# A six-phase image network with scan, attention and expert layers

A Trainium2 kernel in raw Bass, and a series of changes to it. Each change is traced through the code, then its result is given.

The kernel keeps the activations of four images in one SBUF tensor `X` and lets six phases update it in place. Each phase makes a `Core` with one `Queue` per engine; Python calls record operations and the producers they wait for, and nothing is issued until `finish` plays the queues. `count` numbers only the operations that some wait has marked `used`, and each engine's semaphore in a phase counts those, while DMAs have semaphores of their own. Most phases cut an image into six chunks of 384 columns and interleave the chunks as generators, with matmuls into PSUM, VectorE and ScalarE steps and a residual add into `X`. At the end of a phase every queue waits for the last operation of every queue and for all its DMAs before the buffers are released.

## The inputs

The reference program's inputs, by name, type and shape:

~~~text
x: float32 [4, 128, 48, 48]
L0_conv_ln1_g: float32 [128]
L0_conv_ln1_b: float32 [128]
L0_conv_in_proj_w: float32 [512, 128]
L0_conv_conv_w: float32 [256, 1, 3, 3]
L0_conv_conv_b: float32 [256]
L0_conv_x_proj_w: float32 [4, 40, 256]
L0_conv_dt_w: float32 [4, 256, 8]
L0_conv_dt_b: float32 [4, 256]
L0_conv_A_logs: float32 [4, 256, 16]
L0_conv_Ds: float32 [4, 256]
L0_conv_outn_g: float32 [256]
L0_conv_outn_b: float32 [256]
L0_conv_out_proj_w: float32 [128, 256]
L1_conv_w_off: float32 [27, 128, 3, 3]
L1_conv_b_off: float32 [27]
L1_conv_weight: float32 [128, 128, 3, 3]
L1_conv_gamma: float32 [128]
L1_conv_beta: float32 [128]
L1_conv_run_mean: float32 [128]
L1_conv_run_var: float32 [128]
L2_attn_tok_W: float32 [128, 128]
L2_attn_tok_b: float32 [128]
L2_attn_ln1_g: float32 [8, 128]
L2_attn_ln1_b: float32 [8, 128]
L2_attn_Wq: float32 [8, 128, 128]
L2_attn_bq: float32 [8, 128]
L2_attn_Wk: float32 [8, 128, 128]
L2_attn_bk: float32 [8, 128]
L2_attn_Wv: float32 [8, 128, 128]
L2_attn_bv: float32 [8, 128]
L2_attn_Wo: float32 [8, 128, 128]
L2_attn_bo: float32 [8, 128]
L2_attn_ln2_g: float32 [8, 128]
L2_attn_ln2_b: float32 [8, 128]
L2_attn_W1: float32 [8, 128, 512]
L2_attn_b1: float32 [8, 512]
L2_attn_W2: float32 [8, 512, 128]
L2_attn_b2: float32 [8, 128]
L2_attn_proj: float32 [8, 44, 16]
L2_attn_enc_lin_W: float32 [128, 10]
L2_attn_enc_lin_b: float32 [10]
L2_attn_dec_lin_W: float32 [10, 128]
L2_attn_dec_lin_b: float32 [128]
L2_ffn_gate_w: float32 [64, 128]
L2_ffn_gate_b: float32 [64]
L2_ffn_weight1: float32 [64, 129, 512]
L2_ffn_weight2: float32 [64, 513, 128]
L3_attn_qkv_w: float32 [384, 128]
L3_attn_qkv_b: float32 [384]
L3_attn_out_w: float32 [128, 128]
L3_attn_out_b: float32 [128]
L3_ffn_gate_w: float32 [64, 128]
L3_ffn_gate_b: float32 [64]
L3_ffn_weight1: float32 [64, 129, 512]
L3_ffn_weight2: float32 [64, 513, 128]
~~~

## The kernel

This version passes the check below. Parts that the changes do not touch are left out, as marked.

~~~python
import numpy as np
import concourse.bass as bass
from concourse import mybir
from contextlib import ExitStack
F32 = mybir.dt.float32
BF16 = mybir.dt.bfloat16
I32 = mybir.dt.int32
U32 = mybir.dt.uint32
ALU = mybir.AluOpType
ACT = mybir.ActivationFunctionType
AX = mybir.AxisListType
B, C, HH, WW = 4, 128, 48, 48
L = HH * WW
T = B * L
CH = 384
class Op:
    def __init__(self, q):
        self.q, self.used, self.value, self.sem = q, False, 0, None
class Dma:
    def __init__(self, sem, value):
        self.sem, self.value, self.used = sem, value, True
class Queue:
    def __init__(self, core, name):
        self.core, self.name, self.items, self.last = core, name, [], None
    def wait(self, *producers):
        for p in producers:
            if p is None:
                continue
            if isinstance(p, (list, tuple)):
                self.wait(*p)
                continue
            p.used = True
            self.items.append((None, p))
    def __call__(self, fn, *producers):
        self.wait(*producers)
        op = Op(self)
        self.items.append((fn, op))
        self.last = op
        return op
    def tables(self, name):
        self.items.append((lambda e: e.preload_act_table_set(name), Op(self)))
    def dma(self, sem, out, in_, *producers, **kw):
        self.wait(*producers)
        sem.count += 16
        d = Dma(sem.handle, sem.count)
        self.items.append((lambda e: e.dma_start(out, in_, **kw), d))
        return d
    def gather(self, sem, out, table, idx, *producers):
        self.wait(*producers)
        sem.count += 16
        d = Dma(sem.handle, sem.count)
        self.items.append((lambda e: e.indirect_dma_start(
            out=out, out_offset=None, in_=table,
            in_offset=bass.IndirectOffsetOnAxis(ap=idx, axis=0)), d))
        return d
    def count(self):
        n = 0
        for fn, op in self.items:
            if fn is not None and isinstance(op, Op) and op.used:
                n += 1
                op.value = n
        return n
    def play(self, eng, sem):
        seen = {}
        for fn, op in self.items:
            if fn is None:
                if seen.get(op.sem.num, 0) < op.value:
                    eng.wait_ge(op.sem, op.value)
# ... lines 69 to 76 left out
    def __init__(self, handle):
        self.handle, self.count = handle, 0
class Core:
    def __init__(self, nc, name, shared):
        self.nc, self.name, self.shared = nc, name, shared
        self.ctx = ExitStack()
        self.pe, self.v, self.s, self.g, self.sy = (Queue(self, n) for n in ("pe", "v", "s", "g", "sy"))
        self.queues = [self.pe, self.v, self.s, self.g, self.sy]
        self.dmas = []
    def sb(self, name, shape, dt=F32):
        return self.ctx.enter_context(self.nc.sbuf_tensor(f"{self.name}_{name}", shape, dt))
    def ps(self, name, shape, dt=F32):
        return self.ctx.enter_context(self.nc.psum_tensor(f"{self.name}_{name}", shape, dt))
    def dsem(self, name):
        d = DmaSem(self.shared.enter_context(self.nc.semaphore(f"{self.name}_{name}")))
        self.dmas.append(d)
        return d
    def finish(self):
        ends = [q.last for q in self.queues if q.last is not None]
        ends += [Dma(d.handle, d.count) for d in self.dmas if d.count]
        for q in self.queues:
            q.wait(*ends)
        sems = []
        for q in self.queues:
            q.count()
            s = self.shared.enter_context(self.nc.semaphore(f"{self.name}_{q.name}"))
            sems.append(s)
            for fn, op in q.items:
                if fn is not None and isinstance(op, Op):
                    op.sem = s
        with self.nc.Block() as block:
            for q, s, deco in zip(self.queues, sems,
                                  (block.tensor, block.vector, block.scalar, block.gpsimd, block.sync)):
                def body(eng, q=q, s=s):
                    q.play(eng, s)
                deco(body)
        self.ctx.close()
def mm(pe, out, lhsT, rhs, start, stop, *producers):
    return pe(lambda e: e.matmul(out, lhsT, rhs, start=start, stop=stop, skip_group_check=True), *producers)
def layer0(nc, sems, A, X, K):
    k = Core(nc, "a", sems)
    pe, v, s, g, sy = k.pe, k.v, k.s, k.g, k.sy
    CS = 768
    N = 16
# ... lines 121 to 137 left out
    XC = k.sb("XC", [128, 2, 2, L])
    Y = k.sb("Y", [128, 2, 2, L])
# ... lines 140 to 145 left out
    H = dBu
    hC = k.sb("hC", [128, 2, CS])
    carry = k.sb("carry", [128, 2, N])
    t1 = k.sb("t1", [128, CH])
    t2 = k.sb("t2", [128, 2, CH])
    t3 = k.sb("t3", [128, 2, CH])
    sp = k.sb("sp", [128, 4, CH])
    t4 = k.sb("t4", [128, CH])
    pY = k.ps("pY", [128, 2 * CS])
    pB = k.ps("pB", [128, 2, 1024])
    pM = k.ps("pM", [128, 1, 512])
    for b in range(B):
        sy.dma(lx, X[:, b * L:(b + 1) * L], A["x"][b])
    cl = None
    for dst, src in ((w_in[:, :], A["a_in"]), (w_x[:, :, :, :], A["a_x"]), (w_dt[:, :, :], A["a_dt"]),
                     (col[:, :], A["a_col"]), (w_o[:, :, :], A["a_o"]), (al[:, :, :, :], A["a_al"]),
                     (sel0[:, :], A["sel0"])):
        cl = s.dma(load, dst, src)
    xl = Dma(lx.handle, lx.count)
    s.tables("natural_log_exp_and_others")
    ea = s(lambda e: e.activation(al[:, :, :, :], al[:, :, :, :], ACT.Exp), cl)
    ea = v(lambda e: e.tensor_scalar(al[:, :, :, :], al[:, :, :, :], -1.0, None, ALU.mult), ea)
    cd = []
    for h in range(2):
        for t in range(9):
            cd.append(v(lambda e, h=h, t=t: e.tensor_scalar(cdiag[:, h, t, :], K["ident"], convw[:, h, t:t + 1],
                                                            None, ALU.mult), cl))
    selr = v(lambda e: e.tensor_copy(sel[:, :], sel0[:, :]), cl)
    dsr = None
    for h in range(2):
        dsr = v(lambda e, h=h: e.tensor_reduce(dsum[:, h:h + 1], Ds[:, h, :], AX.X, ALU.add), cl)
    zp = g(lambda e: e.memset(xpad[:, :, :], 0.0))
    free = [None, None]
    turn = [0]
    def slot():
        i = 0
        turn[0] += 1
        return i, pM[:, i, :]
    def ln_rows(src, n, srcs, mat, sq, cen, scale_ops):
        i, p = slot()
        for j in range(n):
            m = mm(pe, p[:, 0:CH], mat, src(j), j == 0, j == n - 1, srcs, free[i])
        cs_ = []
        for j in range(n):
            c = v(lambda e, j=j, p=p: e.tensor_tensor(cen(j), src(j), p[:, 0:CH], ALU.subtract), m, scale_ops)
            cs_.append(c)
        free[i] = cs_[-1]
        qs = []
        for j in range(n):
            qs.append(s(lambda e, j=j: e.activation(sq(j), cen(j), ACT.Square), cs_[j]))
        i, p = slot()
        for j in range(n):
            m = mm(pe, p[:, 0:CH], mat, sq(j), j == 0, j == n - 1, qs[j], free[i])
        r = s(lambda e: e.activation(t1[:, :], p[:, 0:CH], ACT.Ln, bias=K["eps5"]), m, scale_ops)
        free[i] = r
        return s(lambda e: e.activation(t1[:, :], t1[:, :], ACT.Exp, scale=-0.5), r)
    state = {"t1": None, "t4": None, "t2": None, "t3": None, "xpad": None, "xc": [None, None], "y": [None, None], "sp": None}
    def ln_x(b, c):
        col0 = b * L + c * CH
        src = X[:, col0:col0 + CH]
        r = ln_rows(lambda j: src, 1, [xl, state["x"]], K["j128"], lambda j: t2[:, 1, :], lambda j: t2[:, 0, :],
                    [state["t2"], state["t1"]])
        r = v(lambda e: e.tensor_tensor(t2[:, 0, :], t2[:, 0, :], t1[:, :], ALU.mult), r)
        state["t1"] = r
        r = v(lambda e: e.tensor_scalar(t2[:, 0, :], t2[:, 0, :], lng, lnb, ALU.mult, ALU.add), r)
        return r
    state["x"] = None
    def silu(out, pin, bias, *producers):
        if bias is None:
            a = s(lambda e: e.activation(out, pin, ACT.Exp, scale=-1.0), *producers)
        else:
# ... lines 217 to 219 left out
        a = v(lambda e: e.reciprocal(out, out), a)
        if bias is None:
            a = v(lambda e: e.tensor_tensor(out, pin, out, ALU.mult), a)
        else:
# ... lines 224 to 226 left out
    def front(b):
        bb = b % 2
        for h in range(2):
            last = []
            for c in range(6):
                r = ln_x(b, c)
                yield
                i, p = slot()
                m = mm(pe, p[:, 0:CH], w_in[:, h * 128:h * 128 + 128], t2[:, 0, :], True, True, r, free[i])
                state["t2"] = m
                o = s(lambda e, c=c, p=p: e.activation(xpad[:, 1 + 8 * c:9 + 8 * c, 1:49],
                                                       p[:, 0:CH].rearrange("p (a b) -> p a b", b=48), ACT.Copy),
# ... lines 239 to 246 left out
                    m = mm(pe, p[:, 0:CH].rearrange("p (a b) -> p a b", b=48), cdiag[:, h, t, :],
                           xpad[:, 8 * c + dy:8 * c + dy + 8, dx:dx + 48], t == 0, t == 8,
                           last, cd, free[i])
                o, f = silu(XC[:, bb, h, c * CH:(c + 1) * CH], p[:, 0:CH], convb[:, h, :], m, state["xcfree"][bb])
                free[i] = f
                q = v(lambda e, c=c, h=h: e.tensor_scalar(Y[:, bb, h, c * CH:(c + 1) * CH],
                                                          XC[:, bb, h, c * CH:(c + 1) * CH], dsum[:, h:h + 1], None,
                                                          ALU.mult), o, dsr, state["yfree"][bb])
                yield
            state["xpad"] = m
            state["xc"][bb] = o
            state["y"][bb] = q
    state["xcfree"] = [None, None]
    state["yfree"] = [None, None]
    def back(b):
        bb = b % 2
        for c in range(6):
            cc = slice(c * CH, (c + 1) * CH)
            r = ln_rows(lambda j, cc=cc: Y[:, bb, j, cc], 2, [state["ydone"][bb]], K["j256"], lambda j: t2[:, j, :],
                        lambda j: t3[:, j, :], [state["t2"], state["t3"], state["t1"]])
            yield
            ys = []
            for j in range(2):
                q = v(lambda e, j=j: e.tensor_tensor(t3[:, j, :], t3[:, j, :], t1[:, :], ALU.mult), r)
                ys.append(v(lambda e, j=j: e.tensor_scalar(t3[:, j, :], t3[:, j, :], og[:, j, :], ob[:, j, :],
                                                           ALU.mult, ALU.add), q))
                state["t1"] = q
            yield
            state["t2"] = r
            r = ln_x(b, c)
            yield
            zz = []
            for j in range(2):
                i, p = slot()
                m = mm(pe, p[:, 0:CH], w_in[:, 256 + j * 128:384 + j * 128], t2[:, 0, :], True, True, r, free[i])
                z, f = silu(t4[:, :], p[:, 0:CH], None, m, zz[-1:] or state["t4"])
                free[i] = f
                zz.append(v(lambda e, j=j: e.tensor_tensor(t3[:, j, :], t3[:, j, :], t4[:, :], ALU.mult),
                            z, ys[j]))
            state["t2"] = m
            state["t4"] = zz[-1]
            yield
            i, p = slot()
            for j in range(2):
                m = mm(pe, p[:, 0:CH], w_o[:, j, :], t3[:, j, :], j == 0, j == 1, zz[j], free[i])
            state["t3"] = m
            xs = X[:, b * L + c * CH:b * L + (c + 1) * CH]
            o = v(lambda e, p=p, xs=xs: e.tensor_tensor(xs, xs, p[:, 0:CH], ALU.add), m)
            free[i] = o
            yield
        state["yfree"][bb] = o
    state["ydone"] = [None, None]
    def view(t, o, ck):
        if o == 0:
# ... lines 301 to 366 left out
    SEG = ((0, 512), (512, 768)), ((0, 256), (256, 768))
    units = []
    for b in range(B):
        for o in range(2):
            for d in range(2):
                for ck in ((0, 1, 2) if d == 0 else (2, 1, 0)):
                    units.append((b, o, d, ck, len(units) % 2))
    import itertools
    for _ in front(0):
        pass
# ... lines 377 to 386 left out
    def unit(ui, u):
# ... lines 388 to 416 left out
        for n in range(N):
            for part in range(2):
# ... lines 419 to 421 left out
                if part == 0:
                    mB = m
                    if pend is not None:
                        yacc(n - 1, pend, yev)
                else:
# ... lines 427 to 471 left out
        if o == 1 and d == 1 and ck == 0:
            state["ydone"][bb] = evs
            for _ in bg:
                pass
# ... lines 476 to 487 left out
def layer1(nc, sems, A, X, K):
    k = Core(nc, "b", sems)
    pe, v, s, g, sy = k.pe, k.v, k.s, k.g, k.sy
    NT = L // 128
    ident = K["ident"]
    tab = [nc.dram_tensor(f"b_tab{b}", (49 * 49, 512), F32, kind="Internal").ap() for b in range(B)]
# ... lines 494 to 502 left out
    TT = k.sb("TT", [48, 48, 128])
# ... lines 504 to 506 left out
    S = k.sb("S", [128, 2, 9, 128])
# ... lines 508 to 659 left out
def run_tasks(tasks, threads):
    tasks = list(tasks)
    live = [None] * len(threads)
    while tasks or any(live):
        for n, th in enumerate(threads):
            if live[n] is None and tasks:
                live[n] = tasks.pop(0)(th)
            if live[n] is not None:
                try:
                    next(live[n])
                except StopIteration:
                    live[n] = None
# ... lines 672 to 693 left out
def layer2a(nc, sems, A, X, K):
    k = Core(nc, "c", sems)
    pe, v, s, g, sy = k.pe, k.v, k.s, k.g, k.sy
    NH, M, EPS, RATIO = 8, 44, 1e-4, 44 ** -0.5
    NF = NH * M
    FC = ((0, 128), (128, 256), (256, 352))
    ident = K["ident"]
    scr = nc.dram_tensor("c_scr", (B, 128, L), F32, kind="Internal").ap()
# ... lines 702 to 712 left out
    W = k.sb("W", [128, 2, 4 * 128 + 512 + 512 + NF + 12])
    bv = k.sb("bv", [1, 2, 128])
    KF = k.sb("KF", [128, 18, NF])
    V = k.sb("V", [128, 18, 129])
    Q = k.sb("Q", [128, 2, L])
    U = k.sb("U", [128, 1, L])
    ctx = k.sb("ctx", [128, 2, 2, 3, 128])
    MX = k.sb("MX", [128, 18, 8])
# ... lines 721 to 729 left out
    for dst, src in ((decb[:, :], A["c_decb"]), (sincos[:, :, :], A["c_sc"]), (rot[:, :], A["c_rot"]), (maskc[:, :, :], A["c_mask"]),
                     (d8[:, :], A["c_d8"]), (misc[:, :], A["c_misc"]), (dec[:, :], A["c_dec"])):
        cl = s.dma(cl_s, dst, src)
    for b in range(B):
        sc = sy.dma(sc_s, scr[b], X[:, b * L:(b + 1) * L])
    on = v(lambda e: e.memset(ones[:, :], 1.0))
    on = v(lambda e: e.memset(V[:, :, 128:129], 1.0))
    ctxz = v(lambda e: e.memset(ks[:, :], 0.0))
    wl = [None, None]
    def load_w(i, *producers):
        sy.dma(wl_s[i % 2], bv[:, i % 2, :], A["c_bv"][i:i + 1], *producers)
        d = sy.dma(wl_s[i % 2], W[:, i % 2, :], A["c_W"][i])
        p = W[:, i % 2, 1536:1536 + NF]
        wl[i % 2] = g(lambda e: e.tensor_scalar(p, p, 0.5, None, ALU.mult), d)
    def wsl(i, a, n):
        return W[:, i % 2, a:a + n]
    def wcol(i, n):
        return W[:, i % 2, 1536 + NF + n:1536 + NF + n + 1]
# ... lines 748 to 751 left out
    def xs(b, c):
        return X[:, b * L + c * CH:b * L + (c + 1) * CH]
    def tok(b, c):
        def task(th):
            yield from ln_chunk(k, K, th, xs(b, c), th.t[0][:, :], th.t[1][:, :], cl, th.done)
            m = mm(pe, th.pa[:, 0:CH], misc[:, 0:128], th.t[0][:, :], True, True, th.op)
            n = c % 3
            pd = sy.dma(pe_s[n], th.t[2][:, :], A["c_pe"][:, c * CH:(c + 1) * CH], th.done, pdone[n])
            yield
            x = xs(b, c)
            r = v(lambda e: e.scalar_tensor_tensor(out=x, in0=th.pa[:, 0:CH], scalar=misc[:, 138:139],
                                                   in1=th.t[2][:, :], op0=ALU.add, op1=ALU.add), m, pd, sc)
            th.done = xr[b][c] = pdone[n] = r
        return task
    pdone = [None] * 3
    def task_a(n, c):
        i, b = n // B, n % B
        def task(th):
            t0, t1, t2 = (th.t[j][:, :] for j in range(3))
            sm = small[id(th)]
            yield from ln_chunk(k, K, th, xs(b, c), t0, t1, xr[b][c], th.done, wl[i % 2],
                                affine=(wcol(i, 0), wcol(i, 1)), out=t2)
            u = th.op
            pa, pb = th.pa[:, 0:CH], th.pb[:, 0:CH]
            for t in range(3):
                mm(pe, th.pa[:, t * 128:(t + 1) * 128], t2[:, t * 128:(t + 1) * 128], wsl(i, 256, 128),
                   True, False, u)
                m = mm(pe, th.pa[:, t * 128:(t + 1) * 128], ones[0:1, :], bv[:, i % 2, :], False, True, on)
            vv = s(lambda e: e.activation(V[:, 3 * c:3 * c + 3, 0:128],
                                          th.pa[:, 0:CH].rearrange("p (t n) -> p t n", t=3), ACT.Copy),
                   m, kfree[0])
            yield
            for w, dst, bias in ((1, 0, 3), (0, 1, 2)):
                qd = Q[:, n % 2, c * CH:(c + 1) * CH]
                m = mm(pe, pb, wsl(i, w * 128, 128), t2, True, True, u, th.op)
                a = s(lambda e, bias=bias: e.activation(t0, pb, ACT.Identity, bias=wcol(i, bias)), m)
                yield
# ... lines 789 to 818 left out
    def task_m(n):
        i, b = n // B, n % B
        def task(th):
            while any((n, c) not in akd for c in range(6)):
                yield
            deps = [akd[n, c] for c in range(6)]
            r = v(lambda e: e.tensor_reduce(mx2[:, :], MX[:, :, :].rearrange("p t h -> p h t"), AX.X, ALU.max), deps)
            m = pe(lambda e: e.transpose(pM[0:8, 0:128], mx2[:, :], ident), r, cfree[0], cfree[1])
            yield
            r = v(lambda e: e.tensor_reduce(mxs[:, 8:9], pM[0:8, 0:128], AX.X, ALU.max), m)
            r = v(lambda e: e.tensor_scalar(mxs[:, 0:8], ident[0:8, 0:8], mxs[:, 8:9], None, ALU.mult), r)
            m = mm(pe, pM[:, 0:8], ones[:, :], mxs[:, 0:8], True, True, r)
            yield
            mb = v(lambda e: e.tensor_copy(mxb[:, :], pM[:, 0:8]), m)
            for c in range(6):
                kf = KF[:, 3 * c:3 * c + 3, :]
                kh = kf.rearrange("p t (h m) -> p t h m", h=NH)
                r = v(lambda e, kh=kh: e.tensor_tensor(
                    kh, kh, mxb[:, :].unsqueeze(1).unsqueeze(3).broadcast_to([128, 3, NH, M]), ALU.subtract), mb)
                r = s(lambda e, kf=kf: e.activation(kf, kf, ACT.Exp), r)
                r = g(lambda e, kf=kf: e.tensor_scalar(kf, kf, EPS, RATIO, ALU.add, ALU.mult), r)
                yield
                for t in range(3 * c, 3 * c + 3):
                    for f, (a0, a1) in enumerate(FC):
                        m = mm(pe, pC[0:a1 - a0, f * 129:(f + 1) * 129], KF[:, t, a0:a1], V[:, t, :],
                               t == 0 and f == 0, t == 17, r, on)
                yield
            kfree[0] = m
            cc = ctx[:, n % 2, :, :, :]
            r = v(lambda e: e.tensor_tensor(cc[0:96, 0, 2, :], pC[0:96, 258:386], maskc[0:96, 2, :], ALU.mult),
                  m, cl, cfree[n % 2], ctxz)
            for f in range(2):
                r = v(lambda e, f=f: e.tensor_tensor(cc[:, 0, f, :], pC[:, f * 129:f * 129 + 128], maskc[:, f, :],
                                                     ALU.mult), m, cl)
            r2 = v(lambda e: e.tensor_copy(ks[:, 0:2], pC[:, 0:258].rearrange("p (f n) -> p f n", n=129)[:, :, 128]), m)
            r2 = v(lambda e: e.tensor_copy(ks[0:96, 2:3], pC[0:96, 386:387]), r2)
            yield
            for f, (a0, a1) in enumerate(FC):
                z = a1 - a0
                r = v(lambda e, f=f, z=z: e.tensor_scalar(cc[0:z, 1, f, :], maskc[0:z, f, :], ks[0:z, f:f + 1], None,
                                                          ALU.mult), r2, r)
            cfree[0] = cfree[1] = None
            mdone[n] = r
        return task
    def task_b(n, c):
        i, b = n // B, n % B
        def task(th):
            while n not in mdone:
                yield
            t0, t1 = th.t[0][:, :], th.t[1][:, :]
            QF = th.t[3][:, :].rearrange("p (t f) -> p t f", t=3)
            QT = th.t[4][:, :].rearrange("p (f t) -> p f t", f=3)
# ... lines 871 to 922 left out
            yield
            yield from ln_chunk(k, K, th, x, t0, t1, r, affine=(wcol(i, 5), wcol(i, 6)),
                                out=U[:, 0, c * CH:(c + 1) * CH])
            bdone[n, c] = th.op
            th.done = th.op
        return task
    def task_c(n, c):
        i, b = n // B, n % B
        def task(th):
            while any((n, cc) not in bdone for cc in range(6)):
                yield
            G = th.t[3][:, :], th.t[4][:, :]
            gt = [G[0][:, 0:CH], G[0][:, CH:2 * CH], G[1][:, 0:CH], G[1][:, CH:2 * CH]]
            u = U[:, 0, c * CH:(c + 1) * CH]
            fs = [th.done, th.done]
            gs = []
            for j in range(4):
                pp = (th.pa, th.pb)[j % 2]
                m = mm(pe, pp[:, 0:CH], wsl(i, 512 + j * 128, 128), u, True, True, bdone[n, c], fs[j % 2], th.done)
                r = s(lambda e, pp=pp, j=j: e.activation(gt[j], pp[:, 0:CH], ACT.Gelu, bias=wcol(i, 8 + j)),
                      m, [bdone[n, cc] for cc in range(6)])
                fs[j % 2] = r
                gs.append(r)
                if j % 2:
                    yield
            for j in range(4):
                m = mm(pe, th.pa[:, 0:CH], wsl(i, 1024 + j * 128, 128), gt[j], j == 0, j == 3, gs[j], fs[0])
            x = xs(b, c)
            r = v(lambda e: e.scalar_tensor_tensor(out=x, in0=th.pa[:, 0:CH], scalar=wcol(i, 7), in1=x, op0=ALU.add,
                                                   op1=ALU.add), m)
            yield
            if i == 3:
                m = mm(pe, th.pb[0:10, 0:CH], misc[:, 128:138], x, True, True, r, fs[1])
                r = s(lambda e: e.activation(th.t[0][0:10, :], th.pb[0:10, 0:CH], ACT.Gelu, bias=misc[0:10, 139:140]),
                      m)
                m = mm(pe, th.pa[:, 0:CH], dec[:, 0:128], th.t[0][0:10, :], True, True, r)
                yield
                r = s(lambda e: e.activation(x, th.pa[:, 0:CH], ACT.Identity, bias=decb[:, :]), m, r)
            xr[b][c] = th.done = r
            ufree[0] = r
        return task
    s.tables("natural_log_exp_and_others")
    load_w(0)
    load_w(1)
    run_tasks([tok(b, c) for b in range(B) for c in range(6)], threads)
    STEPS = 8 * B
    run_tasks([task_a(0, c) for c in range(6)] + [task_m(0)], threads)
    for n in range(STEPS):
        i = n // B
        if n % B == 0 and 1 <= i and i + 1 < 8:
            load_w(i + 1, pe.last, v.last, s.last, g.last)
        ts = []
        for c in range(6):
            ts.append(task_b(n, c))
            if n + 1 < STEPS:
                ts.append(task_a(n + 1, c))
        if n + 1 < STEPS:
            ts.append(task_m(n + 1))
        run_tasks(ts, threads)
        run_tasks([task_c(n, c) for c in range(6)], threads)
        s.tables("natural_log_exp_and_others")
    def fin(b, c):
        def task(th):
            nn = c % 3
            d = sy.dma(pe_s[nn], th.t[0][:, :], scr[b][:, c * CH:(c + 1) * CH], th.done, pdone[nn], sc)
            x = xs(b, c)
            r = s(lambda e: e.activation(x, x, ACT.Tanh), xr[b][c])
            yield
            r = v(lambda e: e.tensor_tensor(x, x, th.t[0][:, :], ALU.add), r, d)
            th.done = pdone[nn] = r
        return task
    run_tasks([fin(b, c) for b in range(B) for c in range(6)], threads)
    k.finish()
def experts(nc, sems, A, X, K, name):
    k = Core(nc, name, sems)
    pe, v, s, g, sy = k.pe, k.v, k.s, k.g, k.sy
    E, GE, NB = 64, 4, 3
    ident = K["ident"]
    w1d, w2d = A[f"{name}_w1"], A[f"{name}_w2"]
# ... lines 1002 to 1007 left out
    XT = k.sb("XT", [128, 72, 128])
    LG = k.sb("LG", [128, 2, L])
    R = k.sb("R", [128, L])
    P = k.sb("P", [128, 2, L])
    PT = k.sb("PT", [128, 2, 18, 128])
# ... lines 1013 to 1015 left out
    H = k.sb("H", [128, 2, GE * 16])
    O = k.sb("O", [128, 4, E])
    OE = k.sb("OE", [128, 2, 128])
# ... lines 1019 to 1022 left out
    for dst, src in ((gw[:, :], A[f"{name}_g"]), (b1r[:, :], w1d[:, 128, :]), (b2r[:, :], w2d[:, 512, :])):
        cl = s.dma(load, dst, src)
    s.tables("natural_log_exp_and_others")
    wfree = [None] * NB
    wd = {}
    def fetch(n):
        i = n % NB
        for e0 in range(GE):
            ex = n * GE + e0
            sy.dma(wsem[i], W1[:, i, e0, :], w1d[ex, 0:128, :], wfree[i])
            wd[n] = sy.dma(wsem[i], W2[:, i, e0, :, :].rearrange("p j o -> p (j o)"),
                           w2d[ex, 0:512, :].rearrange("(p j) o -> p (j o)", j=4))
    for n in range(NB):
# ... lines 1036 to 1042 left out
    def norm(b, c):
        def task(th):
            b2, pr = b % 2, b // 2
            x = X[:, b * L + c * CH:b * L + (c + 1) * CH]
            t0, t1 = th.t[0][:, :], th.t[1][:, :]
            yield from ln_chunk(k, K, th, x, t0, t1, th.done)
            r = th.op
            p = th.pa[64 * b2:64 * b2 + 64, 0:CH]
            m = mm(pe, p, gw[:, 0:E], t0, True, True, r, cl)
            r2 = s(lambda e: e.activation(LG[64 * b2:64 * b2 + 64, pr, c * CH:(c + 1) * CH], p, ACT.Identity,
                                          bias=gw[64 * b2:64 * b2 + 64, E:E + 1]), m)
            yield
            for t in range(3):
                m = pe(lambda e, t=t: e.transpose(th.pb[:, t * 128:(t + 1) * 128], t0[:, t * 128:(t + 1) * 128],
                                                  ident), r)
            r = v(lambda e: e.tensor_copy(XT[:, b * 18 + 3 * c:b * 18 + 3 * c + 3, :],
                                          th.pb[:, 0:CH].rearrange("p (t n) -> p t n", t=3)), m, r2)
            th.done = r
            ends[pr] += [r2, r]
# ... lines 1062 to 1065 left out
        def task(th):
            while len(ends[pr]) < 24:
                yield
            lg = LG[:, pr, :]
            mx, nm, sm = st[:, pr, 0:8], st[:, pr, 8:9], st[:, pr, 9:10]
            r = v(lambda e: e.max(mx, lg), ends[pr])
            r2 = v(lambda e: e.tensor_scalar(nm, st[:, pr, 0:1], -1.0, None, ALU.mult), r)
            ex = s(lambda e: e.activation(P[:, pr, :], lg, ACT.Exp, bias=nm, accum_out=sm), r2)
            r = v(lambda e: e.match_replace(R[:, :], mx, lg, -3.0e38), r, xf[1])
            yield
            r = v(lambda e: e.tensor_tensor(R[:, :], R[:, :], lg, ALU.not_equal), r)
            r2 = v(lambda e: e.reciprocal(st[:, pr, 10:11], sm), ex)
            r = v(lambda e: e.scalar_tensor_tensor(out=P[:, pr, :], in0=R[:, :], scalar=st[:, pr, 10:11],
                                                   in1=P[:, pr, :], op0=ALU.mult, op1=ALU.mult), r, r2)
            xf[1] = r
            pr_ = r
            yield
            fs = [th.done, th.done]
            outs = []
            for q in range(0, 18, 4):
                z = min(4, 18 - q)
                pp = (th.pa, th.pb)[q // 4 % 2]
                for t in range(z):
                    m = pe(lambda e, pp=pp, t=t, q=q: e.transpose(
                        pp[:, t * 128:(t + 1) * 128], P[:, pr, (q + t) * 128:(q + t + 1) * 128], ident),
                        pr_, fs[q // 4 % 2])
                r = s(lambda e, pp=pp, q=q, z=z: e.activation(
                    PT[:, pr, q:q + z, :], pp[:, 0:z * 128].rearrange("p (t n) -> p t n", n=128), ACT.Copy), m)
                fs[q // 4 % 2] = r
                outs.append(r)
                yield
            for b2 in range(2):
                b = 2 * pr + b2
                for t in range(18):
                    m = mm(pe, th.pa[:, b2 * E:(b2 + 1) * E], XT[:, b * 18 + t, :], PT[:, pr, t, b2 * E:(b2 + 1) * E],
                           t == 0, t == 17, outs)
                yield
            r = v(lambda e: e.tensor_copy(pool[:, :, 2 * pr:2 * pr + 2],
                                          th.pa[:, 0:2 * E].rearrange("p (b e) -> p e b", b=2)), m)
            th.done = r
            pool_r.append(r)
# ... lines 1107 to 1113 left out
    NG = E // GE
# ... lines 1115 to 1165 left out
    k.finish()
def experts2(nc, sems, A, X, K):
    experts(nc, sems, A, X, K, "d")
def experts3(nc, sems, A, X, K):
    experts(nc, sems, A, X, K, "f")
def attention(nc, sems, A, X, K):
    k = Core(nc, "e", sems)
    pe, v, s, g, sy = k.pe, k.v, k.s, k.g, k.sy
    SCALE = float(1.0 / np.sqrt(32))
    NT = L // 128
    ident = K["ident"]
    load = k.dsem("load")
    w = k.sb("w", [128, 384 + 128 + 4])
    bvr = k.sb("bvr", [1, 256])
    cm = k.sb("cm", [128, 128])
    QK = k.sb("QK", [128, B, 2, L])
    V = k.sb("V", [128, B, NT, 128])
    P = k.sb("P", [128, 2, L])
    T = k.sb("T", [128, 3, 512])
    sm = k.sb("sm", [128, 2, 4, 3])
    On = k.sb("On", [128, 2, 128])
    OT = k.sb("OT", [128, 2, 128])
    for dst, src in ((w[:, :], A["e_w"]), (bvr[:, :], A["e_bv"]), (cm[:, :], A["e_cm"])):
        cl = s.dma(load, dst, src)
    s.tables("natural_log_exp_and_others")
    pctx = ExitStack()
    outer, k.ctx = k.ctx, pctx
    threads = [Thread(k, n, (CH, CH)) for n in range(3)]
    k.ctx = outer
    def qkv(b, c):
        def task(th):
            cs = slice(c * CH, (c + 1) * CH)
            x = X[:, b * L + c * CH:b * L + (c + 1) * CH]
            t0, t1 = th.t[0][:, :], th.t[1][:, :]
            yield from ln_chunk(k, K, th, x, t0, t1, th.done)
            r = th.op
            m = mm(pe, th.pa[:, 0:CH], w[:, 0:128], t0, True, True, r, cl)
            r1 = s(lambda e: e.activation(QK[:, b, 0, cs], th.pa[:, 0:CH], ACT.Identity, bias=w[:, 512:513]), m)
            m = mm(pe, th.pb[:, 0:CH], w[:, 128:256], t0, True, True, r, cl)
            r2 = v(lambda e: e.tensor_scalar(QK[:, b, 1, cs], th.pb[:, 0:CH], w[:, 513:514], None, ALU.add), m)
            yield
            for t in range(3):
                mm(pe, th.pa[:, t * 128:(t + 1) * 128], t0[:, t * 128:(t + 1) * 128], w[:, 256:384], True, False, r1)
                m = mm(pe, th.pa[:, t * 128:(t + 1) * 128], bvr[:, 128:256], bvr[:, 0:128], False, True)
            r = s(lambda e: e.activation(V[:, b, 3 * c:3 * c + 3, :],
                                         th.pa[:, 0:CH].rearrange("p (t n) -> p t n", t=3), ACT.Copy), m, r2)
            th.done = r
        return task
    run_tasks([qkv(b, c) for b in range(B) for c in range(6)], threads)
    dones = [th.done for th in threads]
    pctx.close()
    pS = k.ps("pS", [128, 2560])
    pT = k.ps("pT", [128, 2, 512])
    pO = k.ps("pO", [128, 512])
    tfree = [None] * 3
    ptf = [dones, dones]
    sfree = dones
    pfree = [None, None]
    ofree = dones
    ofr = [None, None]
    nb = 0
    prev = None
    smf = [None, None]
    def front(it):
        nonlocal sfree
        n, b, i, h = it
        nk = (i + 1) * 128
        hs = slice(32 * h, 32 * h + 32)
        q = QK[hs, b, 0, i * 128:nk]
        for a0 in range(0, nk, 512):
            a1 = min(a0 + 512, nk)
            m = mm(pe, pS[:, a0:a1], q, QK[hs, b, 1, a0:a1], True, a1 < nk, sfree, dones)
        m = mm(pe, pS[:, nk - 128:nk], ident, cm[:, :], False, True, cl)
        y = sm[:, n // 4 % 2, h, :]
        r = v(lambda e, nk=nk, y=y: e.tensor_reduce(y[:, 0:1], pS[:, 0:nk], AX.X, ALU.max), m, smf[n // 4 % 2])
        r = v(lambda e, y=y: e.tensor_scalar(y[:, 1:2], y[:, 0:1], -SCALE, None, ALU.mult), r)
        ex = s(lambda e, nk=nk, y=y, n=n: e.activation(P[:, n % 2, 0:nk], pS[:, 0:nk], ACT.Exp, bias=y[:, 1:2],
                                                      scale=SCALE, accum_out=y[:, 2:3]), r, pfree[n % 2])
        sfree = ex
        return ex
    def back(it, ex):
        nonlocal nb, ofree
        n, b, i, h = it
        pend = []
        def av():
            a, m0, m1, ti, r = pend.pop(0)
            for t in range(m0, m1):
                m = mm(pe, pO[:, 32 * h:32 * h + 32], T[:, ti, (t - m0) * 128:(t - m0 + 1) * 128],
                       V[:, b, t, 32 * h:32 * h + 32], t == 0, t == i, r, ofree)
            tfree[ti] = m
            return m
        for t0 in range(0, i + 1, 4):
            t1 = min(t0 + 4, i + 1)
            pi, ti = nb % 2, nb % 3
            for t in range(t0, t1):
                m = pe(lambda e, t=t, t0=t0, pi=pi, n=n: e.transpose(
                    pT[:, pi, (t - t0) * 128:(t - t0 + 1) * 128], P[:, n % 2, t * 128:(t + 1) * 128], ident),
                    ex, ptf[pi])
            z = (t1 - t0) * 128
            if nb % 2:
                r = s(lambda e, z=z, pi=pi, ti=ti: e.activation(T[:, ti, 0:z], pT[:, pi, 0:z], ACT.Copy), m, tfree[ti])
            else:
                r = v(lambda e, z=z, pi=pi, ti=ti: e.tensor_copy(T[:, ti, 0:z], pT[:, pi, 0:z]), m, tfree[ti])
            ptf[pi] = r
            nb += 1
            pend.append((0, t0, t1, ti, r))
            if len(pend) > 1:
                av()
        pfree[n % 2] = m
        while pend:
            m = av()
        if h == 3:
            d = n // 4 % 2
            y = sm[:, d, :, :]
            r = v(lambda e, y=y: e.reciprocal(y[:, :, 1], y[:, :, 2]), m)
            r = v(lambda e, y=y, d=d: e.tensor_tensor(
                On[:, d, :].rearrange("p (h n) -> p h n", h=4), pO[:, 0:128].rearrange("p (h n) -> p h n", h=4),
                y[:, :, 1].unsqueeze(2).broadcast_to([128, 4, 32]), ALU.mult), r)
            smf[d] = r
            m = pe(lambda e, d=d: e.transpose(pO[:, 128:256], On[:, d, :], ident), r)
            r = s(lambda e, d=d: e.activation(OT[:, d, :], pO[:, 128:256], ACT.Copy), m)
            m = mm(pe, pO[:, 256:384], w[:, 384:512], OT[:, d, :], True, True, r)
            x = X[:, b * L + i * 128:b * L + (i + 1) * 128]
            ofree = v(lambda e, x=x: e.scalar_tensor_tensor(out=x, in0=pO[:, 256:384], scalar=w[:, 514:515], in1=x,
                                                            op0=ALU.add, op1=ALU.add), m)
    items = [(b, i, h) for b in range(B) for i in range(NT) for h in range(4)]
    for n, it in enumerate(items):
        it = (n, *it)
        ex = front(it)
        if prev:
            back(*prev)
        prev = (it, ex)
    back(*prev)
    k.finish()
PHASES = (layer0, layer1, layer2a, experts2, attention, experts3)
def program(nc, A, out):
    with ExitStack() as sems:
        Xt = sems.enter_context(nc.sbuf_tensor("X", [128, T], F32))
        cst = sems.enter_context(nc.sbuf_tensor("cst", [128, 4, 128], F32))
        X = Xt[:, :]
        K = {"ident": cst[:, 0, :], "j128": cst[:, 1, :], "j256": cst[:, 2, :],
             "eps5": cst[:, 3, 0:1], "one": cst[:, 3, 1:2]}
        k = Core(nc, "init", sems)
        ld = k.dsem("ld")
        k.sy.dma(ld, cst[:, 0, :], A["ident"])
        k.v(lambda e: e.memset(cst[:, 1, :], 1.0 / 128))
        k.v(lambda e: e.memset(cst[:, 2, :], 1.0 / 256))
        k.v(lambda e: e.memset(cst[:, 3, 0:1], 1e-5))
        k.v(lambda e: e.memset(cst[:, 3, 1:2], 1.0))
        k.finish()
        for phase in PHASES:
            phase(nc, sems, A, X, K)
        k = Core(nc, "fin", sems)
        st = k.dsem("st")
        for b in range(B):
            k.sy.dma(st, out[b], X[:, b * L:(b + 1) * L])
        k.finish()
def layout(i):
    f = np.float32
    asc = np.ascontiguousarray
    a = {}
    a["x"] = asc(i["x"].reshape(B, C, L))
    a["ident"] = np.eye(128, dtype=f)
    a["a_in"] = asc(i["L0_conv_in_proj_w"].T)
    xp = i["L0_conv_x_proj_w"]
    xp = np.concatenate([xp[:, 0:8], xp[:, 8:40], xp[:, 8:40], xp[:, 8:40]], axis=1)
    a["a_x"] = asc(xp.transpose(2, 0, 1).reshape(2, 128, 4, 104).transpose(1, 0, 2, 3))
    a["a_dt"] = asc(i["L0_conv_dt_w"].transpose(2, 0, 1))
    g = [i["L0_conv_conv_b"][:, None], i["L0_conv_conv_w"].reshape(256, 9), i["L0_conv_dt_b"].T, i["L0_conv_Ds"].T,
         i["L0_conv_outn_g"][:, None], i["L0_conv_outn_b"][:, None]]
# ... lines 1336 to 1349 left out
    P = "L2_attn_"
# ... lines 1351 to 1357 left out
    a["c_sc"] = asc(np.stack([np.tile(np.repeat(lpe[:, :8], 2, axis=-1), (1, 8)).T,
                              np.tile(np.repeat(lpe[:, 8:], 2, axis=-1), (1, 8)).T], axis=1))
# ... lines 1360 to 1375 left out
        pb[:, 16 * h:16 * h + 16, h, :] = pt
    cols = [i[P + n][:, :, None] for n in ("ln1_g", "ln1_b", "bq", "bk", "bo", "ln2_g", "ln2_b", "b2")]
    cols.append(i[P + "b1"].reshape(8, 4, 128).transpose(0, 2, 1))
    a["c_W"] = asc(np.concatenate([i[P + "Wq"], i[P + "Wk"], i[P + "Wv"], i[P + "Wo"], i[P + "W1"],
                                   i[P + "W2"].reshape(8, 4, 128, 128).transpose(0, 2, 1, 3).reshape(8, 128, 512),
                                   pb.reshape(8, 128, 352)] + cols, axis=2))
    a["c_bv"] = asc(i[P + "bv"])
    for n, p in (("d", "L2_ffn_"), ("f", "L3_ffn_")):
        gb = i[p + "gate_b"]
        a[n + "_g"] = asc(np.concatenate([i[p + "gate_w"].T, np.concatenate([gb, gb])[:, None]], axis=1))
        a[n + "_w1"] = i[p + "weight1"]
        a[n + "_w2"] = i[p + "weight2"]
    qb = i["L3_attn_qkv_b"]
    a["e_w"] = asc(np.concatenate([i["L3_attn_qkv_w"].T, i["L3_attn_out_w"].T, qb[:128, None], qb[128:256, None],
                                   i["L3_attn_out_b"][:, None], np.zeros((128, 1), f)], axis=1))
    a["e_bv"] = asc(np.concatenate([qb[256:], np.ones(128, f)])[None])
    a["e_cm"] = np.where(np.arange(128)[None] <= np.arange(128)[:, None], f(0), f(-1e30)).astype(f)
    return a
def kernel(**inputs):
    import concourse.bacc as _bacc
    from concourse import mybir as _mybir
    from concourse.bass_utils import run_bass_kernel_spmd as _run
    inputs = {n: np.asarray(v) for n, v in inputs.items()}
    arrays = {f"in_{n}": v for n, v in layout(inputs).items()}
    nc = _bacc.Bacc("TRN2", target_bir_lowering=False, num_devices=1)
    A = {n[3:]: nc.dram_tensor(n, v.shape, _mybir.dt.from_np(v.dtype), kind="ExternalInput").ap()
         for n, v in arrays.items()}
    out = nc.dram_tensor("out_0", (B, C, L), F32, kind="ExternalOutput").ap()
    program(nc, A, out)
    r = _run(nc, [arrays], core_ids=[0])
    return r.results[0]["out_0"].reshape(B, C, HH, WW)
~~~

## The check

Each version is built for the chip and then run in the instruction-level simulator with its race detector on. The run must end, and the outputs must be finite and agree with the reference within bounds. A version can fail by a data race (a PSUM bank conflict among them), a semaphore race, a deadlock, NaN or inf, wrong values, a read of memory that it has not written, or a refusal by the build. The simulator fills memory that was never written with NaN and refuses most reads of bytes that still belong to an earlier tile.

## Change 1, to the kernel above

This one passes the check and is taken as given; some later changes start from it.

~~~diff
--- before.py
+++ after.py
@@ -1297,8 +1297,9 @@
         prev = (it, ex)
     back(*prev)
     k.finish()
-PHASES = (layer0, layer1, layer2a, experts2, attention, experts3)
-def program(nc, A, out):
+PHASES = (("a", layer0), ("b", layer1), ("c", layer2a),
+          ("d", experts2), ("e", attention), ("f", experts3))
+def program(nc, A, out, scr, phases, inject, dump):
     with ExitStack() as sems:
         Xt = sems.enter_context(nc.sbuf_tensor("X", [128, T], F32))
         cst = sems.enter_context(nc.sbuf_tensor("cst", [128, 4, 128], F32))
@@ -1312,9 +1313,13 @@
         k.v(lambda e: e.memset(cst[:, 2, :], 1.0 / 256))
         k.v(lambda e: e.memset(cst[:, 3, 0:1], 1e-5))
         k.v(lambda e: e.memset(cst[:, 3, 1:2], 1.0))
+        if inject is not None:
+            for b in range(B):
+                k.sy.dma(ld, X[:, b * L:(b + 1) * L], inject[b])
         k.finish()
-        for phase in PHASES:
-            phase(nc, sems, A, X, K)
+        for name, phase in PHASES:
+            if name in phases:
+                phase(nc, sems, A, X, K)
         k = Core(nc, "fin", sems)
         st = k.dsem("st")
         for b in range(B):
@@ -1391,16 +1396,21 @@
     a["e_bv"] = asc(np.concatenate([qb[256:], np.ones(128, f)])[None])
     a["e_cm"] = np.where(np.arange(128)[None] <= np.arange(128)[:, None], f(0), f(-1e30)).astype(f)
     return a
-def kernel(**inputs):
+def make(inputs, phases, inject, dump=()):
     import concourse.bacc as _bacc
     from concourse import mybir as _mybir
-    from concourse.bass_utils import run_bass_kernel_spmd as _run
-    inputs = {n: np.asarray(v) for n, v in inputs.items()}
+    nc = _bacc.Bacc("TRN2", target_bir_lowering=False, num_devices=1)
     arrays = {f"in_{n}": v for n, v in layout(inputs).items()}
-    nc = _bacc.Bacc("TRN2", target_bir_lowering=False, num_devices=1)
+    if "X" in inject:
+        arrays["in_inject"] = inject["X"]
     A = {n[3:]: nc.dram_tensor(n, v.shape, _mybir.dt.from_np(v.dtype), kind="ExternalInput").ap()
          for n, v in arrays.items()}
     out = nc.dram_tensor("out_0", (B, C, L), F32, kind="ExternalOutput").ap()
-    program(nc, A, out)
+    program(nc, A, out, None, phases, A.get("inject"), dump)
+    return nc, arrays, ["out_0"]
+def kernel(**inputs):
+    from concourse.bass_utils import run_bass_kernel_spmd as _run
+    inputs = {n: np.asarray(v) for n, v in inputs.items()}
+    nc, arrays, _ = make(inputs, [n for n, _ in PHASES], {})
     r = _run(nc, [arrays], core_ids=[0])
     return r.results[0]["out_0"].reshape(B, C, HH, WW)
~~~

## Change 2, on top of change 1

~~~diff
--- before.py
+++ after.py
@@ -961,7 +961,7 @@
             xr[b][c] = th.done = r
             ufree[0] = r
         return task
-    s.tables("natural_log_exp_and_others")
+    pl = s(lambda e: e.preload_act_table_set("natural_log_exp_and_others"))
     load_w(0)
     load_w(1)
     run_tasks([tok(b, c) for b in range(B) for c in range(6)], threads)
~~~

In `layer2a` the table preload before the first `load_w` is queued by calling `s` directly instead of through `s.tables`, and its result is bound to `pl`. Two things are to be checked: whether any wait is placed on the preload through `pl` or `s.last` before a later ScalarE operation replaces it, and whether the preload keeps its place in the queue and its table set.

`Queue.__call__` sets `self.last = op`, which `Queue.tables` does not, so the preload is now `s.last`. The next two lines, `load_w(0)` and `load_w(1)`, pass no producers. The call `load_w(i + 1, pe.last, v.last, s.last, g.last)` is first reached at `n` = 4. By then `task_a` has queued `vv = s(...)` and `task_c` of step 3 has queued 24 `Gelu` activations, so `s.last` is a `Gelu`. `finish` takes `q.last`, which for ScalarE is a `Tanh` from `fin`. The diff adds the name `pl` and hands it to nothing. An operation becomes `used` only inside `wait`, so the preload stays unused, `count` gives it no number, and no ScalarE count moves.

With no producers, `self.wait(*producers)` appends nothing. `s(...)` therefore appends one pair of a lambda and an `Op` at the point where `tables` appended the same pair, behind the constant loads that `s.dma` queued and ahead of the `tok` tasks. The lambda calls `preload_act_table_set` with the same string, so place and table set are kept.

Verdict: it passes the check.

Result: the version passed the check.

## Change 3, on top of change 2

~~~diff
--- before.py
+++ after.py
@@ -162,7 +162,7 @@
                      (sel0[:, :], A["sel0"])):
         cl = s.dma(load, dst, src)
     xl = Dma(lx.handle, lx.count)
-    s.tables("natural_log_exp_and_others")
+    s(lambda e: e.preload_act_table_set("natural_log_exp_and_others"))
     ea = s(lambda e: e.activation(al[:, :, :, :], al[:, :, :, :], ACT.Exp), cl)
     ea = v(lambda e: e.tensor_scalar(al[:, :, :, :], al[:, :, :, :], -1.0, None, ALU.mult), ea)
     cd = []
@@ -961,7 +961,7 @@
             xr[b][c] = th.done = r
             ufree[0] = r
         return task
-    pl = s(lambda e: e.preload_act_table_set("natural_log_exp_and_others"))
+    s.tables("natural_log_exp_and_others")
     load_w(0)
     load_w(1)
     run_tasks([tok(b, c) for b in range(B) for c in range(6)], threads)
~~~

The preload in `layer0` is now queued by calling `s` directly, and the one before `load_w(0)` in `layer2a` goes back to `s.tables`. Two things are to be checked: whether the `layer0` preload, now recorded in `s.last`, is replaced there before any wait takes it as a producer, and whether nothing in `layer2a` still refers to `pl`.

`s(...)` with no producers appends the preload and sets `self.last`; its result is bound to no name. The very next statement, `ea = s(lambda e: e.activation(al[:, :, :, :], al[:, :, :, :], ACT.Exp), cl)`, calls the same queue and overwrites `self.last`. No line between the two can pass the preload to `wait`, the only place that sets `p.used = True`. The preload stays unused, `count` skips it, and the `Exp` keeps its number. It also keeps its place, behind the seven `s.dma(load, dst, src)` and ahead of the `Exp`, with the same set name.

`pl` was bound by the line that the diff takes out. `load_w(0)` and `load_w(1)` pass no producers, and the call in the `STEPS` loop takes `s.last`, which `tables` leaves alone; at `n` = 4 that is a `Gelu` of step 3. The line now reads as in the printed kernel, which binds no `pl` there. The preload in `layer2a` is again an `Op` that only the queue's item list holds, so it carries no increment.

Verdict: it passes the check.

Result: the version passed the check.

## Change 4, on top of change 1

~~~diff
--- before.py
+++ after.py
@@ -980,7 +980,7 @@
             ts.append(task_m(n + 1))
         run_tasks(ts, threads)
         run_tasks([task_c(n, c) for c in range(6)], threads)
-        s.tables("natural_log_exp_and_others")
+        s(lambda e: e.preload_act_table_set("natural_log_exp_and_others"))
     def fin(b, c):
         def task(th):
             nn = c % 3
~~~

At the end of each step of the `STEPS` loop in `layer2a`, the table preload is queued by calling `s` directly instead of through `s.tables`. Two things are to be checked: whether the operation that `load_w` receives as `s.last` can carry the semaphore increment that its wait needs, and whether that wait covers every earlier ScalarE read of the `W` half being reloaded.

`Queue.__call__` sets `self.last = op`, so after each step `s.last` is the preload. At `n` = 4 `load_w` passes it to `wait`: `used` becomes True, and `count` numbers the preload directly above the 24 `Gelu` activations that `task_c` queued in step 3. All of them increment ScalarE's one semaphore in this phase, and TensorE waits on it by count for each `gs[j]`. Such a count names a `Gelu` only if the increments land in queue order.

The preload has no producers, so no wait of its own holds its increment behind the last `Gelu` activations ahead of it. It is a table load: the Trainium skill, page "ScalarE: Activation LUTs", says that it copies a backing slot into the active tables, and gives no completion order against the ACTIVATEs ahead. With its increment in early, TensorE's wait for count k is met by k - 1 earlier increments and the preload's, while that `Gelu` has not written `gt[j]`. Two updates can meet one wait: a semaphore race.

The reload itself is covered. Half 0 was read as bias through `wcol(0, ...)`, and SyncE's wait needs every `Gelu` increment as well. That does not help TensorE.

Verdict: it fails with a semaphore race.

Result: the version failed with a semaphore race.

~~~text
SemaphoreRace: Activation (I-75958) increments semaphore 136:c_s from 570 to 571 and is not ordered after PE (I-47670)'s wait for it >= 565, which can be met by Activation (I-75947) (incremented it to 565) and also by this update: on hardware the wait may pass after either.
~~~
